# A change to a kernel

A Trainium2 kernel in raw Bass. Each change is traced through the code before it is run; then its result is given, and at the end why.

## The inputs

From the reference program:

~~~python
kernel_name = 'mk_prb_d1_jaxref_r4_513f70'
~~~

The reference program's inputs, by name, type and shape:

~~~text
L0_attn_x: float32 [1, 2048, 512]
L0_attn_slope_rate: float32 [16, 1, 1]
L0_attn_W_qkvu: float32 [2048, 512]
L0_attn_W_out: float32 [512, 512]
L0_ffn_w_router: float32 [512]
L0_ffn_wq: float32 [512, 2048]
L0_ffn_bq: float32 [2048]
L0_ffn_wk: float32 [512, 1024]
L0_ffn_bk: float32 [1024]
L0_ffn_wv: float32 [512, 1024]
L0_ffn_bv: float32 [1024]
L0_ffn_wo: float32 [2048, 512]
L0_ffn_w_gate: float32 [512, 2048]
L0_ffn_w_up: float32 [512, 2048]
L0_ffn_w_down: float32 [2048, 512]
L0_ffn_ln1_w: float32 [512]
L0_ffn_ln2_w: float32 [512]
~~~

## The kernel

This version passes the check below. Parts that the changes do not touch are left out, as marked.

~~~python
import concourse.bass as bass
from concourse import mybir
from contextlib import ExitStack
P = 128
N_TOK, DM = 2048, 512
NH, DH = 16, 32
NK = DM // P
GROUP = 256
G = N_TOK // GROUP
CH = GROUP // P
N_TILES = N_TOK // P
SEL = N_TOK // 8
NS = SEL // P
FH, FKV, FD = 16, 8, 128
FF = 2048
NPROJ = 8
PER_SLOT = NPROJ // CH
XT_AHEAD = 4
LN_AHEAD = 5
NX = 3
NBASE = 6
def build(nc, x, WT, WoT, s_hid, s_row, s_head, w_router, wq, bq, wk, bk, wv, bv, wo, w_gate, w_up,
          w_down, ln1, ln2, rope, scores, out):
    f32, f32r, bf16, i32 = mybir.dt.float32, mybir.dt.float32r, mybir.dt.bfloat16, mybir.dt.int32
    ALU, ACT = mybir.AluOpType, mybir.ActivationFunctionType
    V, S, T, Q = nc.vector, nc.scalar, nc.tensor, nc.gpsimd
# ... lines 27 to 32 left out
    with ctx:
        def sb(name, shape, dt=f32, c=ctx):
            return c.enter_context(nc.sbuf_tensor(name, shape, dt))
        ident = sb("ident", [P, P])
        tri = sb("tri", [P, P], bf16)
        below = sb("below", [P, P], bf16)
        above = sb("above", [P, P], bf16)
        ones_sq = sb("ones_sq", [P, P], bf16)
        XX = sb("XX", [P, 2 * NX, DM])
        small = sb("small", [P, 200])
        taken = [0]
        def col(n):
            taken[0] += n
            assert taken[0] <= 200
            return small[:, taken[0] - n:taken[0]]
# ... lines 48 to 51 left out
        score_all, n_ge, n_gt, n_eq, rank, chosen, place, before = (col(N_TILES) for _ in range(8))
        stats = sb("stats", [P, NX, 6])
        mv = sb("mv", [P, NX, 2])
        chosen_b = sb("chosen_b", [P, N_TILES], bf16)
# ... lines 56 to 65 left out
        KT, QT, UT = (sb(n, [P, 2, NK, GROUP], f32, ca) for n in ("KT", "QT", "UT"))
        VT = sb("VT", [P, 2, CH, DM], f32, ca)
        BASE = sb("BASE", [P, NBASE, DM], f32, ca)
# ... lines 69 to 73 left out
        DEC = sb("DEC", [P, NH, P], f32, ca)
        QD = sb("QD", [P, NK, P], f32, ca)
        KD = sb("KD", [P, DM], f32, ca)
        A = sb("A", [P, NH, P], f32, ca)
        state, state_dec, kv_new = (sb(n, [P, NK, P], f32, ca) for n in ("state", "state_dec", "kv_new"))
        BM = sb("BM", [P, P], f32, ca)
        ca.close()
        raw_qkvu = [m[:].rearrange("p b k m -> p (b k m)").rearrange("p (k n) -> p k n", k=NK)
                    for m in (KT, QT, VT, UT)]
        raw_wo = A[:].rearrange("p (k h) m -> p k (h m)", k=NK)
        X, XN = XX[:, 0:NX, :], XX[:, NX:, :]
        s_bc = XX[:, 0:4, :].rearrange("p c d -> p (c d)")
        seen = XX[:, 4:6, :].rearrange("p c d -> p (c d)").bitcast(bf16)
        one_hot = s_bc.bitcast(bf16).rearrange("p (n s) -> p n s", n=N_TILES)
        lag = BASE[:, NBASE - 1, 0:P]
        ahead = BASE[:, NBASE - 1, P:2 * P]
        cb = ExitStack()
        raw = [sb(f"raw{i}", [P, 4, DM], f32, cb) for i in range(2)]
        whi = [sb(f"whi{i}", [P, 4, DM], f32r, cb) for i in range(3)]
# ... lines 93 to 95 left out
        CS = sb("CS", [P, 2, SEL], f32, cb)
        bvb = sb("bvb", [P, FKV * FD], f32, cb)
        bqk = sb("bqk", [P, FKV + FH], f32, cb)
# ... lines 99 to 108 left out
        SM, PR = (sb(n, [P, 3 * P], f32, cb) for n in ("SM", "PR"))
        PN = sb("PN", [P, 2, 3 * P], f32, cb)
# ... lines 111 to 118 left out
        def wide(w):
            return lambda i: w.rearrange("(k p) n -> p k n", p=P)[:, :, i * DM:(i + 1) * DM]
        def tall(w):
            return lambda i: w.rearrange("(h p) n -> p h n", p=P)[:, 4 * i:4 * i + 4, :]
# ... lines 123 to 129 left out
        STEPS = FH + 3
        units_of_step = {0: (8, 9), 1: (10,), 2: (11,), 4: (12,), 6: (13,), 9: (14,), 11: (15,)}
        def kq_unit(h):
            return 9 + h // 2 if h >= 4 else 6
        def kq_count(u):
            return sum(units[n][0][0] != "V" for n in range(u + 1))
        rank_in = {(N_TILES - 4, 0): (0, 3), (N_TILES - 4, 1): (3, 6), (N_TILES - 3, 0): (6, 9),
                   (N_TILES - 3, 1): (9, 12), (N_TILES - 2, 0): (12, 14), (N_TILES - 2, 1): (14, N_TILES)}
        split_after = {0: "Q2", 2: "O1", 6: "Q3", 7: "O2", 10: "O3", 12: "G0", 15: "U0"}
        B = [ctx.enter_context(nc.psum_tensor(f"bank{i}", [P, 512], f32)) for i in range(8)]
        def xt_bank(M):
            return B[6] if M == 1 else B[5]
        def tiles4(ap):
            return ap.rearrange("p (k m) -> p k m", k=4)
        def sems(names):
            return [ctx.enter_context(nc.semaphore(n)) for n in names.split()]
        class Chain:
            def __init__(self, eng, done):
                self.eng, self.done, self.n = eng, done, 0
            def link(self, ins):
                self.n += 1
                ins.then_inc(self.done, 1)
                self.eng.wait_ge(self.done, self.n)
        x_in = sems("x_in_0 x_in_1 x_in_2")
        const_in, sbc_in, score_out = sems("const_in sbc_in score_out")
# ... lines 155 to 157 left out
        part_in, picked, scattered = sems("part_in picked scattered")
        consts, slopes_ok, iota_ok, masks_ok, tok_ok, lag_ok = sems("consts slopes_ok iota_ok masks_ok tok_ok lag_ok")
        decays_ok, dec_ok, bm_ok, causal_ok = sems("decays_ok dec_ok bm_ok causal_ok")
        w_hi, w_lo, w_lo_pool = sems("w_hi w_lo w_lo_pool")
        var_ok, sd_ln_ok, xn_ok, score_ok, base_ok = sems("var_ok sd_ln_ok xn_ok score_ok base_ok")
        xt_ps, xt_hi, xt_lo, proj_ps, proj_sb = sems("xt_ps xt_hi xt_lo proj_ps proj_sb")
        k_hi, q_hi, k_lo, q_lo, q_dec, kt_ps, k_dec = sems("k_hi q_hi k_lo q_lo q_dec kt_ps k_dec")
        s_ps, masked, inter_ps, kv_ps, kv_masked, pv_ps = sems("s_ps masked inter_ps kv_ps kv_masked pv_ps")
        state_dk, state_ok, uo_ok, sq_ok, uo_hi, uo_lo = sems("state_dk state_ok uo_ok sq_ok uo_hi uo_lo")
        rms_ps, sd_o_ok, out_ps, final_ok = sems("rms_ps sd_o_ok out_ps final_ok")
        rank_ok, cnt_ps, oh_ok, idx_ps, idx_ok = sems("rank_ok cnt_ps oh_ok idx_ps idx_ok")
        dve_chain, pool_chain = sems("dve_chain pool_chain")
        fw_hi, fw_lo = sems("fw_hi fw_lo")
        var_s_ok, sd_s_ok, hs_ok, ht_ps, tab_ps = sems("var_s_ok sd_s_ok hs_ok ht_ps tab_ps")
        cs_ok, ht_hi, ht_lo = sems("cs_ok ht_hi ht_lo")
        unit_ps, unit_b, staged_ok, unit_hi, unit_lo = sems("unit_ps unit_b staged_ok unit_hi unit_lo")
        sc_ps, sm_ok, exp_ok, pn_ok, pt_ps, pt_hi, pt_lo = sems("sc_ps sm_ok exp_ok pn_ok pt_ps pt_hi pt_lo")
# ... lines 175 to 177 left out
        def last_use(b):
            if b < 0:
                return unit_ps, 0
            k, i = order[b][0], int(order[b][1])
            if k in "KVQ":
                return unit_ps, [u for u, (name, _) in enumerate(units) if name == order[b]][-1] + 1
            return {"O": (wo_ps, 4 * i + 4), "G": (g_ps, 2 * i + 2), "U": (u_ps, 2 * i + 2),
                    "D": (down_ps, i + 1)}[k]
        def proj_tiles(N):
            group = N // CH + 1
            return [NPROJ * group + PER_SLOT * (N % CH) + i for i in range(PER_SLOT)] if group < G else []
# ... lines 189 to 191 left out
        def _(sp):
            def load_x(M):
                if M >= NX:
                    sp.wait_ge(base_ok, M - NX + 1)
                sp.dma_start(X[:, M % NX, :], x_t[M]).then_inc(x_in[M % NX], 16)
            def load_block(b):
                k = order[b]
                if b >= 2:
                    sp.wait_ge(fw_hi, b - 1), sp.wait_ge(fw_lo, b - 1)
                sp.dma_start(raw[b % 2][:], source[k[0]](int(k[1]))).then_inc(raw_in[b % 2], 16)
            def store(N):
                sp.wait_ge(final_ok, N + 1)
                sp.dma_start(out_t[N], BASE[:, N % NBASE, :]).then_inc(stored[N % 2], 16)
            load_x(0)
            load_x(1)
            for n, q in enumerate((1, 0, 2, 3)):
                sp.dma_start(raw_qkvu[n], WT_v[:, :, q * DM:(q + 1) * DM]).then_inc(w_raw[n], 16)
                if n == 0:
                    load_x(2)
                    for dst, src in ((wr_b[:], w_router.partition_broadcast(P)), (shid, s_hid),
                                     (KD[:], s_row.partition_broadcast(P)), (shead, s_head.partition_broadcast(P))):
                        sp.dma_start(dst, src).then_inc(const_in, 16)
            sp.dma_start(raw_wo, WoT_v).then_inc(w_raw[4], 16)
            load_x(NX), load_x(NX + 1)
            for N in slots_of_chunks:
                M = N + LN_AHEAD
                if N >= 2:
                    store(N - 2)
                if M < N_TILES:
                    if M + 2 < N_TILES and M + 2 > NX + 1:
                        load_x(M + 2)
                    if M % 4 == 3:
                        sp.wait_ge(score_ok, M + 1)
                        sp.dma_start(scores_t[:, M - 3:M + 1], score_all[:, M - 3:M + 1],
                                     allow_slow_non_contiguous=True).then_inc(score_out, 16)
                if N == N_TILES - XT_AHEAD:
                    sp.wait_ge(score_out, 16 * N_TILES // 4)
                    sp.wait_ge(xt_ps, N_TILES), sp.wait_ge(base_ok, N_TILES)
                    sp.dma_start(s_bc, scores.partition_broadcast(P)).then_inc(sbc_in, 16)
                if N == N_TILES - CH:
                    sp.wait_ge(proj_ps, NPROJ * G)
                    load_block(0)
                    load_block(1)
                    sp.dma_start(bqk[:, 0:FKV], bk).then_inc(part_in, 16)
                    sp.dma_start(bqk[:, FKV:], bq).then_inc(part_in, 16)
                    sp.dma_start(ln12[:, 0, :], ln1).then_inc(part_in, 16)
                    sp.dma_start(ln12[:, 1, :], ln2).then_inc(part_in, 16)
                    sp.dma_start(bvb[:], bv.partition_broadcast(P)).then_inc(part_in, 16)
                    load_block(2)
            store(N_TILES - 2)
# ... lines 242 to 245 left out
            for c in range(2):
                sp.wait_ge(stored[c], 16 * N_TILES // 2)
        @block.scalar
        def _(act):
            def weights_hi(n):
                act.wait_ge(w_raw[n], 16)
                q = (1, 0, 2, 3, 0)[n]
                dst, src = (Wh[:, :, q * DM:(q + 1) * DM], raw_qkvu[n]) if n < 4 else (Woh[:], raw_wo)
                S.activation(dst, src, ACT.Copy).then_inc(w_hi, 1)
            def ln_sd(first, count):
                act.wait_ge(var_ok, first + count), act.wait_ge(consts, 1)
                s = first % NX
                S.activation(sd_ln[:, s:s + count], mv[:, s:s + count, 1], ACT.Sqrt, bias=eps_ln)\
                    .then_inc(sd_ln_ok, count)
            def xt_high(M):
                act.wait_ge(xt_ps, M + 1)
                act.wait_ge(proj_ps, NPROJ * max(M // CH - 1, 0))
                bank = xt_bank(M)
                S.activation(xTh[:, M // CH % 2, :, M % CH * P:(M % CH + 1) * P], tiles4(bank[:]), ACT.Copy)\
                    .then_inc(xt_hi, 1)
            def evacuate(tile):
                g, i = tile // NPROJ, tile % NPROJ
                name, j = "KQVU"[i // 2], i % 2
                act.wait_ge(proj_ps, tile + 1)
                if j == 0:
                    used = CH * max(g - 1, 0)
                    if name == "K":
                        act.wait_ge(w_lo, 1), act.wait_ge(k_lo, used), act.wait_ge(kt_ps, used), act.wait_ge(k_hi, used)
                    if name == "Q":
                        act.wait_ge(w_lo, 2), act.wait_ge(q_lo, 2 * used), act.wait_ge(q_dec, used)
                        act.wait_ge(q_hi, 2 * used)
                    if name == "V":
                        act.wait_ge(w_lo_pool, 1), act.wait_ge(pv_ps, used), act.wait_ge(kv_ps, used)
                    if name == "U":
                        act.wait_ge(w_lo_pool, 2), act.wait_ge(uo_ok, used)
                if name == "V":
                    dst = VT[:, g % 2, j, :]
                else:
                    dst = {"K": KT, "Q": QT, "U": UT}[name][:, g % 2, 2 * j:2 * j + 2, :].rearrange("p k m -> p (k m)")
                S.activation(dst, B[2 + tile % 2][:], ACT.Silu if name in "KQ" else ACT.Copy).then_inc(proj_sb, 1)
            def k_high(N):
                act.wait_ge(proj_sb, NPROJ * (N // CH) + 2)
                act.wait_ge(s_ps, 2 * N), act.wait_ge(k_lo, N)
                cols = slice(N % CH * P, (N % CH + 1) * P)
                S.activation(kh[:], KT[:, N // CH % 2, :, cols], ACT.Copy).then_inc(k_hi, 1)
            def q_high(N, half):
                act.wait_ge(proj_sb, NPROJ * (N // CH) + 4), act.wait_ge(bm_ok, 1)
                act.wait_ge(s_ps, 2 * N + half), act.wait_ge(q_lo, 2 * N + half)
                cols = slice(N % CH * P, (N % CH + 1) * P)
                for r in range(4):
                    rows = slice(DH * r, DH * r + DH)
                    ins = S.activation(QBh[rows, :, r, :], QT[rows, N // CH % 2, 2 * half:2 * half + 2, cols], ACT.Copy)
                ins.then_inc(q_hi, 1)
            def rms_sd(N):
                act.wait_ge(rms_ps, N + 1)
                act.wait_ge(final_ok, N)
                S.activation(sd_o, B[7][:, 0:1], ACT.Sqrt, scale=1.0 / DM, bias=eps_rms).then_inc(sd_o_ok, 1)
            def decay_tables(part):
                act.wait_ge(iota_ok, 3), act.wait_ge(lag_ok, 1), act.wait_ge(slopes_ok, 1)
                for h in range(part * NH // 2, (part + 1) * NH // 2):
                    S.activation(DEC[:, h, :], lag, ACT.Exp, scale=nshead[:, h:h + 1])
                if part:
                    for k in range(NK):
                        S.activation(QD[:, k, :], ahead, ACT.Exp, scale=nshid[:, k:k + 1])
                    S.activation(bdec, shid, ACT.Exp, scale=-float(P))
                    S.activation(KD[:], KD[:], ACT.Exp, scale=age).then_inc(decays_ok, 1)
            def block_hi(b):
                act.wait_ge(raw_in[b % 2], 16 * (b // 2 + 1))
                act.wait_ge(*last_use(b - 3))
                S.activation(whi[b % 3][:], raw[b % 2][:], ACT.Copy).then_inc(fw_hi, 1)
            act.wait_ge(consts, 1)
            S.activation(sd_ln[:, NX - 1:NX], eps_ln, ACT.Sqrt)
# ... lines 318 to 323 left out
            for N in slots_of_chunks:
                tiles = proj_tiles(N)
                M = N + LN_AHEAD
                if N >= 0:
                    q_high(N, 1)
                if tiles:
                    evacuate(tiles[0])
                if N == -2:
                    weights_hi(2)
                if N == -1:
                    ln_sd(M, 1)
                    k_high(0)
                    q_high(0, 0)
                    evacuate(tiles[1])
# ... lines 338 to 341 left out
                if N >= 1:
                    rms_sd(N - 1)
                if M < N_TILES and N != -1:
                    ln_sd(M, 1)
                if tiles and N != -1:
                    evacuate(tiles[1])
                if 0 <= N < N_TILES - 1:
                    k_high(N + 1)
                    q_high(N + 1, 0)
                if N == -2:
                    weights_hi(3)
                if N + XT_AHEAD < N_TILES and N != -1:
                    xt_high(N + XT_AHEAD)
                if tiles and N != -1:
                    evacuate(tiles[2])
                if N == -2:
                    weights_hi(4)
                if N >= N_TILES - CH:
                    block_hi(N - (N_TILES - CH))
                if N >= 0:
                    act.wait_ge(uo_ok, N + 1)
                    act.wait_ge(rms_ps, N)
                    S.activation(sq[:], tiles4(B[4][:]), ACT.Square).then_inc(sq_ok, 1)
                    act.wait_ge(out_ps, N), act.wait_ge(uo_lo, N)
                    S.activation(uoh[:], uo[:], ACT.Copy).then_inc(uo_hi, 1)
                if tiles:
                    evacuate(tiles[3])
            def norm_sd(n, func_input, scale, bias):
                S.activation(sd_s, func_input, ACT.Sqrt, scale=scale, bias=bias).then_inc(sd_s_ok, 1)
            def hidden_high(n):
                act.wait_ge(ht_ps, n + 1), act.wait_ge(part_in, 16 * 5)
                if n:
                    act.wait_ge(unit_ps, len(units))
                else:
                    act.wait_ge(final_ok, N_TILES)
                for k in range(NK):
                    ins = S.activation(HTh[:, k, :], B[k // 2][:, (k % 2) * SEL:(k % 2 + 1) * SEL], ACT.Copy,
                                       scale=ln12[:, n, k:k + 1])
                    if k % 2:
                        ins.then_inc(ht_hi, 1)
            def unit_bias(u):
                k, p = units[u]
                if k[0] == "V":
                    return
                act.wait_ge(unit_ps, u + 1)
                if u >= 2:
                    act.wait_ge(staged_ok, u - 1)
                for i in range(2):
                    head = 4 * int(k[1]) + 2 * p + i + (FKV if k[0] == "Q" else 0)
                    ins = S.activation(qb[:, u % 2, i, :], B[u % 2][:, i * SEL:(i + 1) * SEL], ACT.Identity,
                                       bias=bqk[:, head:head + 1])
                ins.then_inc(unit_b, 1)
            def unit_dst(u, part):
                k, p = units[u]
                i = int(k[1])
                if k[0] == "V":
                    return (Vh, Vl)[part][:, p, i * DM:(i + 1) * DM]
                dst = ((KRh, KRl) if k[0] == "K" else (QRh, QRl))[part]
                return dst[:, 4 * i + 2 * p:4 * i + 2 * p + 2, :].rearrange("p h m -> p (h m)")
            def unit_high(u):
                act.wait_ge(staged_ok, u + 1)
                S.activation(unit_dst(u, 0), staged[:, u % 2, :], ACT.Copy).then_inc(unit_hi, 1)
            act.wait_ge(var_s_ok, 1)
            norm_sd(0, mv[:, 0:NS, 1], 1.0, eps_ln)
# ... lines 406 to 418 left out
            for h in range(STEPS):
# ... lines 420 to 427 left out
                if 1 <= h <= FH:
                    act.wait_ge(pt_ps, h)
                    if h >= 3:
                        act.wait_ge(ot_ps, h - 2)
                    S.activation(PTh[:, (h - 1) % 2, :], B[4][:, 0:3 * P], ACT.Copy).then_inc(pt_hi, 1)
                if 2 <= h <= FH + 1:
                    act.wait_ge(ot_ps, h - 1)
                    if h >= 4:
                        act.wait_ge(wo_ps, h - 3)
                    S.activation(OTh[:, (h - 2) % 2, :], B[5][:, 0:SEL], ACT.Copy).then_inc(ot_hi, 1)
                for u in units_of_step.get(h, ()):
                    unit_bias(u)
# ... lines 440 to 445 left out
            for j in range(4):
# ... lines 447 to 453 left out
                for p in range(2):
                    m = 2 * j + p
                    act.wait_ge(mt_ok, m + 1)
                    S.activation(QRh[:, 2 * m:2 * m + 2, :].rearrange("p h m -> p (h m)"), staged[:, m % 2, :],
                                 ACT.Copy).then_inc(mt_hi, 1)
                for b in range(block_of[f"G{j}"] + 4, (block_of[f"G{j + 1}"] if j < 3 else len(order)) + 3):
                    if b < len(order):
                        block_hi(b)
        @block.vector
        def _(dve):
# ... lines 464 to 467 left out
            def ln_stats(M):
                s = M % NX
                dve.wait_ge(x_in[s], 16 * (M // NX + 1))
                dve.wait_ge(xn_ok, max(M - NX + 1, 0))
                ch.link(V.bn_stats(stats[:, s, :], X[:, s, :]))
                V.bn_aggr(mv[:, s, :], stats[:, s, :]).then_inc(var_ok, 1)
            def ln_norm(M):
                s = M % NX
                dve.wait_ge(sd_ln_ok, M + 1)
                ch.link(V.reciprocal(rstd[:, s:s + 1], sd_ln[:, s:s + 1]))
                if M >= NX:
                    dve.wait_ge(xt_ps, M - NX + 1), dve.wait_ge(base_ok, M - NX + 1)
                V.tensor_scalar(XN[:, s, :], X[:, s, :], mv[:, s, 0:1], rstd[:, s:s + 1], ALU.subtract,
                                ALU.mult).then_inc(xn_ok, 1)
            def router(M):
                dve.wait_ge(const_in, 64), dve.wait_ge(xn_ok, M + 1)
                V.tensor_tensor_reduce(out=kv_new[:].rearrange("p k m -> p (k m)"), in0=XN[:, M % NX, :], in1=wr_b[:],
                                       scale=1.0, scalar=0.0, op0=ALU.mult, op1=ALU.add,
                                       accum_out=score_all[:, M:M + 1]).then_inc(score_ok, 1)
            def xt_low(M):
                at = slice(M % CH * P, (M % CH + 1) * P)
                dve.wait_ge(xt_hi, M + 1)
                V.tensor_tensor(xTl[:, M // CH % 2, :, at], tiles4(xt_bank(M)[:]), xTh[:, M // CH % 2, :, at].bitcast(f32),
                                ALU.subtract).then_inc(xt_lo, 1)
            def weights_lo(n):
                dve.wait_ge(w_hi, n + 1)
                q = (1, 0, 2, 3, 0)[n]
                dst, hi, src = (Wl[:, :, q * DM:(q + 1) * DM], Wh[:, :, q * DM:(q + 1) * DM], raw_qkvu[n]) \
                    if n < 4 else (Wol[:], Woh[:], raw_wo)
                V.tensor_tensor(dst, src, hi.bitcast(f32), ALU.subtract).then_inc(w_lo, 1)
            def rank_tokens(first, last):
                if first == 0:
                    dve.wait_ge(sbc_in, 16), dve.wait_ge(score_ok, N_TILES)
                    ch.link(V.memset(n_ge, 0.0))
                for n in range(first, last):
                    me = score_all[:, n:n + 1]
                    if n:
                        ch.link(V.tensor_scalar(seen[:, 0:n * P], s_bc[:, 0:n * P], me, None, ALU.is_ge, ALU.add,
                                                accum_out=n_ge[:, n:n + 1]))
                    ch.link(V.tensor_scalar(seen[:, n * P:], s_bc[:, n * P:], me, None, ALU.is_gt, ALU.add,
                                            accum_out=n_gt[:, n:n + 1]))
                    ch.link(V.scalar_tensor_tensor(out=seen[:, 0:P], in0=s_bc[:, n * P:(n + 1) * P], scalar=me,
                                                   in1=below[:], op0=ALU.is_equal, op1=ALU.mult,
                                                   accum_out=n_eq[:, n:n + 1]))
                if last < N_TILES:
                    return
                ch.link(V.tensor_tensor(rank, n_ge, n_gt, ALU.add))
                ch.link(V.tensor_tensor(rank, rank, n_eq, ALU.add))
                V.tensor_scalar(chosen, rank, float(SEL), None, ALU.is_lt)
                V.tensor_scalar(chosen_b[:], rank, float(SEL), None, ALU.is_lt).then_inc(rank_ok, 1)
            def place_tokens():
                dve.wait_ge(cnt_ps, 1), dve.wait_ge(rank_ok, 1)
                ch.link(V.tensor_copy(n_gt, B[5][:, N_TILES:2 * N_TILES]))
                ch.link(V.tensor_tensor_scan(before, n_gt, n_ge, 0.0, ALU.add, ALU.bypass))
                ch.link(V.tensor_tensor(before, before, n_gt, ALU.subtract))
                ch.link(V.tensor_tensor(place, B[5][:, 0:N_TILES], before, ALU.add))
                ch.link(V.tensor_scalar(n_eq, chosen, -float(N_TOK), float(N_TOK), ALU.mult, ALU.add))
                ch.link(V.tensor_tensor(place, place, n_eq, ALU.add))
                for n in range(N_TILES):
                    ins = V.tensor_scalar(one_hot[:, n, :], slots[:], place[:, n:n + 1], None, ALU.is_equal)
                ins.then_inc(oh_ok, 1)
            def token_indices():
                dve.wait_ge(idx_ps, 1)
                ch.link(V.tensor_copy(idx_f[:], B[5][:, 0:2 * NS]))
                for t in range(NS):
                    ins = V.scalar_tensor_tensor(out=idx[:, t:t + 1], in0=idx_f[:, 2 * t + 1:2 * t + 2],
                                                 scalar=float(P), in1=idx_f[:, 2 * t:2 * t + 1], op0=ALU.mult,
                                                 op1=ALU.add)
                ins.then_inc(idx_ok, 1)
            def q_low(N, half):
                dve.wait_ge(q_hi, 2 * N + half + 1), dve.wait_ge(s_ps, 2 * N + half)
                cols = slice(N % CH * P, (N % CH + 1) * P)
                for r in range(4):
                    rows = slice(DH * r, DH * r + DH)
                    ins = V.tensor_tensor(QBl[rows, :, r, :], QT[rows, N // CH % 2, 2 * half:2 * half + 2, cols],
                                          QBh[rows, :, r, :].bitcast(f32), ALU.subtract)
                ins.then_inc(q_lo, 1)
            def mask(N, half):
                dve.wait_ge(s_ps, 2 * N + half + 1), dve.wait_ge(pv_ps, N), dve.wait_ge(dec_ok, 1)
                for b in range(2):
                    heads = slice(8 * half + 4 * b, 8 * half + 4 * b + 4)
                    V.tensor_tensor(A[:, heads, :], tiles4(B[b][:]), DEC[:, heads, :], ALU.mult).then_inc(masked, 1)
            def state_part(N):
                dve.wait_ge(kv_ps, N + 1), dve.wait_ge(bm_ok, 1)
                dve.wait_ge(score_ok, min(N + LN_AHEAD + 1, N_TILES)), dve.wait_ge(state_ok, N)
                V.tensor_tensor(kv_new[:], tiles4(B[6][:]), BM[:].unsqueeze(1).to_broadcast([P, NK, P]), ALU.mult)\
                    .then_inc(kv_masked, 1)
            def final(N):
                dve.wait_ge(out_ps, N + 1), dve.wait_ge(sd_o_ok, N + 1)
                ch.link(V.reciprocal(r_o, sd_o))
                dve.wait_ge(base_ok, N + 1)
                V.scalar_tensor_tensor(out=BASE[:, N % NBASE, :], in0=B[7][:], scalar=r_o, in1=BASE[:, N % NBASE, :],
                                       op0=ALU.mult, op1=ALU.add).then_inc(final_ok, 1)
            for M in range(CH):
                ln_stats(M)
# ... lines 563 to 571 left out
            V.tensor_scalar(nshead, shead, -1.0, None, ALU.mult)
            V.tensor_scalar(nshid, shid, -1.0, None, ALU.mult).then_inc(slopes_ok, 1)
            dve.wait_ge(iota_ok, 3)
            V.tensor_scalar(lag, lag, 0.0, None, ALU.max).then_inc(lag_ok, 1)
            for M in range(NX):
                router(M)
                dve.wait_ge(score_ok, M + 1)
            ch.link(V.memset(BM[:], 0.0))
            for r in range(4):
# ... lines 581 to 583 left out
            V.memset(state[:], 0.0).then_inc(bm_ok, 1)
            dve.wait_ge(bm_ok, 1)
            for N in slots_of_chunks:
                M = N + LN_AHEAD
                if M < N_TILES:
                    ln_stats(M)
                if (N, 0) in rank_in:
                    rank_tokens(*rank_in[N, 0])
                if N == N_TILES - 1:
                    place_tokens()
                if N >= 0:
                    mask(N, 0)
                if 0 <= N < N_TILES - 1:
                    dve.wait_ge(kt_ps, N + 1), dve.wait_ge(kv_ps, N)
                    V.tensor_tensor(kdec[:], B[5][:], KD[:], ALU.mult).then_inc(k_dec, 1)
                if N >= 0:
                    q_low(N, 1)
                if N == -1:
                    q_low(0, 0)
                if (N, 1) in rank_in:
                    rank_tokens(*rank_in[N, 1])
                if N == N_TILES - 1:
                    token_indices()
                if M < N_TILES:
                    ln_norm(M)
                    dve.wait_ge(state_ok, max(N, 0))
                    router(M)
                    if N < 0:
                        dve.wait_ge(score_ok, M + 1)
                if N >= 0:
                    mask(N, 1)
                    if N >= 1:
                        final(N - 1)
                    if N < N_TILES - 1:
                        q_low(N + 1, 0)
                        state_part(N)
                if N + XT_AHEAD < N_TILES:
                    xt_low(N + XT_AHEAD)
                if N == -2:
                    weights_lo(4)
                if N == -1:
                    dve.wait_ge(decays_ok, 1), dve.wait_ge(masks_ok, 3)
                    V.tensor_tensor(DEC[:], DEC[:], tri[:].unsqueeze(1).to_broadcast([P, NH, P]), ALU.mult)\
                        .then_inc(dec_ok, 1)
                if N >= 0:
                    at = slice(N % CH * P, (N % CH + 1) * P)
                    dve.wait_ge(pv_ps, N + 1), dve.wait_ge(uo_hi, N), dve.wait_ge(uo_lo, N)
                    V.tensor_tensor(uo[:], tiles4(B[4][:]), UT[:, N // CH % 2, :, at], ALU.mult).then_inc(uo_ok, 1)
            dve.wait_ge(picked, 16 * 2 * NS)
            def normed(n, src):
                for t in range(NS):
                    ins = V.tensor_tensor_reduce(out=hs[:, t, :], in0=src[:, t, :], in1=src[:, t, :], scale=1.0,
                                                 scalar=0.0, op0=ALU.mult, op1=ALU.add, accum_out=sumsq[:, t:t + 1])
                ins.then_inc(var_s_ok, 1)
                dve.wait_ge(sd_s_ok, n + 2)
                ch.link(V.reciprocal(r_s, sd_s))
                for t in range(NS):
                    ins = V.tensor_scalar(hs[:, t, :], src[:, t, :], r_s[:, t:t + 1], None, ALU.mult)
                ins.then_inc(hs_ok, 1)
            def hidden_low(n):
                for k in range(NK):
                    dve.wait_ge(ht_hi, NK // 2 * n + k // 2 + 1)
                    V.scalar_tensor_tensor(out=HTl[:, k, :], in0=B[k // 2][:, (k % 2) * SEL:(k % 2 + 1) * SEL],
                                           scalar=ln12[:, n, k:k + 1], in1=HTh[:, k, :].bitcast(f32), op0=ALU.mult,
                                           op1=ALU.subtract).then_inc(ht_lo, 1)
            def low_of(dst, src, high, done):
                V.tensor_tensor(dst, src, high.bitcast(f32), ALU.subtract).then_inc(done, 1)
# ... lines 651 to 669 left out
            def stage(u):
# ... lines 671 to 688 left out
                V.tensor_tensor(staged[:, u % 2, :].rearrange("p (a m) -> p a m", a=2), rope1[:], rope2[:],
                                ALU.add).then_inc(staged_ok, 1)
            def unit_low(u):
                k, p = units[u]
                i = int(k[1])
                dve.wait_ge(unit_hi, u + 1)
                if k[0] == "V":
                    low_of(Vl[:, p, i * DM:(i + 1) * DM], staged[:, u % 2, :], Vh[:, p, i * DM:(i + 1) * DM], unit_lo)
                else:
                    hi, lo = (KRh, KRl) if k[0] == "K" else (QRh, QRl)
                    heads = slice(4 * i + 2 * p, 4 * i + 2 * p + 2)
                    low_of(lo[:, heads, :], staged[:, u % 2, :].rearrange("p (a m) -> p a m", a=2), hi[:, heads, :],
                           unit_lo)
# ... lines 702 to 768 left out
            for t in range(NS):
                V.tensor_scalar(hs[:, t, :], ao[:, t, :], gate[:, t:t + 1], None, ALU.mult).then_inc(delta_ok, 1)
        @block.gpsimd
        def _(pool):
# ... lines 773 to 779 left out
            Q.memset(tri[:], 1.0).then_inc(pool_chain, 1)
            Q.memset(below[:], 1.0).then_inc(pool_chain, 1)
            Q.memset(above[:], 1.0).then_inc(pool_chain, 1)
            Q.memset(ones_sq[:], 1.0)
            pool.wait_ge(pool_chain, 4)
# ... lines 785 to 795 left out
            Q.iota(tok2[:, :, 1], pattern=[[1, N_TILES]], base=0, channel_multiplier=0,
                   allow_small_or_imprecise_dtypes=True).then_inc(tok_ok, 1)
            def base(M):
                pool.wait_ge(xn_ok, M + 1)
                if M >= NBASE:
                    pool.wait_ge(stored[M % 2], 16 * ((M - NBASE) // 2 + 1))
                elif M == NBASE - 1:
                    pool.wait_ge(decays_ok, 1)
                Q.tensor_tensor(BASE[:, M % NBASE, :], X[:, M % NX, :], XN[:, M % NX, :], ALU.add)\
                    .then_inc(base_ok, 1)
            def weights_lo(n):
                pool.wait_ge(w_hi, n + 1)
                Q.tensor_tensor(Wl[:, :, n * DM:(n + 1) * DM], raw_qkvu[n], Wh[:, :, n * DM:(n + 1) * DM].bitcast(f32),
                                ALU.subtract).then_inc(w_lo_pool, 1)
            def q_decayed(N):
                pool.wait_ge(inter_ps, N), pool.wait_ge(decays_ok, 1), pool.wait_ge(proj_sb, NPROJ * (N // CH) + 4)
                Q.tensor_tensor(qdec[:], QT[:, N // CH % 2, :, N % CH * P:(N % CH + 1) * P], QD[:], ALU.mult)\
                    .then_inc(q_dec, 1)
            def state_decayed(N):
                pool.wait_ge(state_ok, N), pool.wait_ge(bm_ok, 1)
                Q.tensor_tensor(state_dec[:], state[:], bdec.unsqueeze(2).to_broadcast([P, NK, P]), ALU.mult)\
                    .then_inc(state_dk, 1)
            def new_state(N):
                pool.wait_ge(kv_masked, N + 1), pool.wait_ge(state_dk, N + 1)
                Q.tensor_tensor(state[:], kv_new[:], state_dec[:], ALU.add).then_inc(state_ok, 1)
            def k_low(N):
                pool.wait_ge(k_hi, N + 1)
                Q.tensor_tensor(kl[:], KT[:, N // CH % 2, :, N % CH * P:(N % CH + 1) * P], kh[:].bitcast(f32),
                                ALU.subtract).then_inc(k_lo, 1)
            def uo_low(N):
                pool.wait_ge(uo_hi, N + 1), pool.wait_ge(out_ps, N)
                Q.tensor_tensor(uol[:], uo[:], uoh[:].bitcast(f32), ALU.subtract).then_inc(uo_lo, 1)
            def gather():
                pool.wait_ge(idx_ok, 1)
                for t in range(NS):
                    for dst, src in ((xs[:, t, :], x), (tab[:, t * 2 * FD:(t + 1) * 2 * FD], rope)):
                        Q.indirect_dma_start(out=dst, out_offset=None, in_=src,
                                             in_offset=bass.IndirectOffsetOnAxis(ap=idx[:, t:t + 1], axis=0))\
                            .then_inc(picked, 16)
            def block_lo(b):
                pool.wait_ge(fw_hi, b + 1)
                pool.wait_ge(*last_use(b - 3))
                Q.tensor_tensor(wlo[b % 3][:], raw[b % 2][:], whi[b % 3][:].bitcast(f32), ALU.subtract)\
                    .then_inc(fw_lo, 1)
# ... lines 840 to 873 left out
            for t in range(NS):
                pool.wait_ge(delta_ok, t + 1)
                Q.indirect_dma_start(out=out, out_offset=bass.IndirectOffsetOnAxis(ap=idx[:, t:t + 1], axis=0),
                                     in_=hs[:, t, :], in_offset=None, compute_op=ALU.add).then_inc(scattered, 16)
            pool.wait_ge(scattered, 16 * NS)
        @block.tensor
        def _(pe):
            def split_matmuls(dst, lhs, rhs, first, last):
                (lh, ll), (rh, rl) = lhs, rhs
                T.matmul(dst, lh, rh, start=first, stop=False)
                T.matmul(dst, lh, rl, start=False, stop=False)
                return T.matmul(dst, ll, rh, start=False, stop=last)
            def transposed(M):
                pe.wait_ge(xn_ok, M + 1), pe.wait_ge(masks_ok, 1)
                if M >= 2:
                    pe.wait_ge(xt_lo, M), pe.wait_ge(k_dec, max(M - XT_AHEAD + 1, 0))
                for k in range(NK):
                    ins = T.transpose(xt_bank(M)[:, k * P:(k + 1) * P], XN[:, M % NX, k * P:(k + 1) * P], ident[:])
                ins.then_inc(xt_ps, 1)
            def nothing(step):
                pass
            def project(tile, beside=nothing):
# ... lines 896 to 909 left out
                for step in range(steps):
# ... lines 911 to 922 left out
                    if step == steps - 1:
                        ins.then_inc(proj_ps, 1)
                    beside(step)
            def score(N, half):
                pe.wait_ge(k_hi, N + 1), pe.wait_ge(q_hi, 2 * N + half + 1)
                pe.wait_ge(k_lo, N + 1), pe.wait_ge(q_lo, 2 * N + half + 1)
                pe.wait_ge(masked, 4 * N + 2 * half)
                for b in range(2):
                    j = 2 * half + b
                    ins = split_matmuls(B[b][:], (kh[:, j, :], kl[:, j, :]),
                                        [q[:, b].rearrange("p r m -> p (r m)") for q in (QBh, QBl)], True, True)
                ins.then_inc(s_ps, 1)
            def rms(N, step):
                if step == 2:
                    pe.wait_ge(sq_ok, N + 1), pe.wait_ge(final_ok, N), pe.wait_ge(consts, 1)
                if step % 3 == 2:
                    k = step // 3
                    ins = T.matmul(B[7][:, 0:1], sq[:, k, :], ones1, start=k == 0, stop=k == NK - 1)
                    if k == NK - 1:
                        ins.then_inc(rms_ps, 1)
            def project_out(N):
                pe.wait_ge(uo_hi, N + 1), pe.wait_ge(uo_lo, N + 1), pe.wait_ge(sd_o_ok, N + 1), pe.wait_ge(w_lo, 3)
                for k in range(NK):
                    ins = split_matmuls(B[7][:], (uoh[:, k, :], uol[:, k, :]), (Woh[:, k, :], Wol[:, k, :]),
                                        k == 0, k == NK - 1)
                ins.then_inc(out_ps, 1)
            def inside(N, step):
                if step == 2:
                    pe.wait_ge(masked, 4 * N + 4)
                if step % 3 == 2:
                    j = step // 3
                    for r in range(4):
                        h = 4 * j + r
                        ins = T.matmul(B[4][DH * r:DH * r + DH, j * P:(j + 1) * P],
                                       VT[:, N // CH % 2, N % CH, DH * h:DH * h + DH], A[:, h, :], start=False,
                                       stop=True, skip_group_check=True)
                    if j == NK - 1:
                        ins.then_inc(pv_ps, 1)
            transposed(0)
            transposed(1)
            for N in slots_of_chunks:
# ... lines 964 to 1002 left out
                if N >= 1:
                    project_out(N - 1)
                pe.wait_ge(proj_sb, NPROJ * (N // CH) + 6)
                if N < N_TILES - 1:
                    pe.wait_ge(k_dec, N + 1), pe.wait_ge(kv_masked, N)
                    for j in range(NK):
                        cols = slice(j * P, (j + 1) * P)
                        ins = T.matmul(B[6][:, cols], kdec[:, cols], VT[:, buf, N % CH, cols], start=True, stop=True)
                    ins.then_inc(kv_ps, 1)
                if N + XT_AHEAD < N_TILES:
                    transposed(N + XT_AHEAD)
                if tiles:
                    project(tiles[2], lambda step: inside(N, step))
                    project(tiles[3])
                else:
                    for step in range(3 * NK):
                        inside(N, step)
                if N == N_TILES - 2:
                    pe.wait_ge(rank_ok, 1), pe.wait_ge(tok_ok, 1), pe.wait_ge(k_dec, N + 1)
                    T.matmul(B[5][:, 0:N_TILES], above[:], chosen_b[:], start=True, stop=True)
                    T.matmul(B[5][:, N_TILES:2 * N_TILES], ones_sq[:], chosen_b[:], start=True, stop=True)\
                        .then_inc(cnt_ps, 1)
            for step in range(3 * NK):
                rms(N_TILES - 1, step)
            project_out(N_TILES - 1)
            def block_ready(b):
                pe.wait_ge(fw_hi, b + 1), pe.wait_ge(fw_lo, b + 1)
            def hidden_transposed(n):
                pe.wait_ge(hs_ok, n + 1)
                pe.wait_ge(masked, 4 * N_TILES)
                if n == 0:
                    pe.wait_ge(final_ok, N_TILES)
                for k in range(NK):
                    for t in range(NS):
                        at = (k % 2) * SEL + t * P
                        ins = T.transpose(B[k // 2][:, at:at + P], hs[:, t, k * P:(k + 1) * P], ident[:])
                ins.then_inc(ht_ps, 1)
            def pair(bank, b, p):
                for i in range(2):
                    cols = slice((2 * p + i) * P, (2 * p + i + 1) * P)
                    for k in range(NK):
                        ins = split_matmuls(bank[:, i * SEL:(i + 1) * SEL], (whi[b % 3][:, k, cols], wlo[b % 3][:, k, cols]),
                                            (HTh[:, k, :], HTl[:, k, :]), k == 0, k == NK - 1)
                return ins
# ... lines 1047 to 1074 left out
            for h in range(STEPS):
# ... lines 1076 to 1093 left out
                if 2 <= h <= FH + 1:
# ... lines 1095 to 1100 left out
                    split_matmuls(B[5][:, P:SEL], (Vh[:, 1, cols], Vl[:, 1, cols]),
                                  (PTh[:, g % 2, SEL:], PTl[:, g % 2, SEL:]), False, True).then_inc(ot_ps, 1)
                if h >= 3:
                    g = h - 3
# ... lines 1105 to 1115 left out
            def gate_up(j):
                for k, done, first in (("G", g_ps, 0), ("U", u_ps, 2)):
                    b = block_of[f"{k}{j}"]
                    block_ready(b)
                    for p in range(2):
                        m = 2 * j + p
                        if m >= 2:
                            pe.wait_ge(sg_ok if k == "G" else mt_ok, m - 1)
                        ins = pair(B[first + m % 2], b, p)
                        ins.then_inc(done, 1)
# ... lines 1126 to 1143 left out
_NAMES = ("w_router", "wq", "bq", "wk", "bk", "wv", "bv", "wo", "w_gate", "w_up", "w_down")
def kernel(**inputs):
# ... lines 1146 to 1148 left out
    W = {k: np.asarray(v) for k, v in inputs.items()}
# ... lines 1150 to 1165 left out
    args = {n[3:]: nc.dram_tensor(n, a.shape, mybir.dt.from_np(a.dtype), kind="ExternalInput").ap()
            for n, a in data.items()}
    scores = nc.dram_tensor("scores", [N_TOK], mybir.dt.float32).ap()
    out = nc.dram_tensor("out", [N_TOK, DM], mybir.dt.float32, kind="ExternalOutput").ap()
# ... lines 1170 to 1173 left out
~~~

## The check

Each version is built for the chip and then run in the instruction-level simulator with its race detector on. The run must end, and the outputs must be finite and agree with the reference within bounds. A version can fail by a data race, a semaphore race, a deadlock, NaN or inf, wrong values, a read of memory that it has not written, or a refusal by the build. The simulator fills memory that was never written with NaN and refuses most reads of bytes that still belong to an earlier tile.

## Change 1, to the kernel above

~~~diff
--- before.py
+++ after.py
@@ -83,7 +83,14 @@
         raw_wo = A[:].rearrange("p (k h) m -> p k (h m)", k=NK)
         X, XN = XX[:, 0:NX, :], XX[:, NX:, :]
         s_bc = XX[:, 0:4, :].rearrange("p c d -> p (c d)")
-        seen = XX[:, 4:6, :].rearrange("p c d -> p (c d)").bitcast(bf16)
+        ties = XX[:, 4:6, :].rearrange("p c d -> p (c d)").bitcast(bf16)
+        cm = ExitStack()
+        sb("weights_there", [P, NK * 5 * DM * 2], f32, cm)
+        marks0 = sb("marks0", [P, N_TOK], bf16, cm)
+        sb("odd_groups_there", [P, NK * GROUP], f32, cm)
+        marks1 = sb("marks1", [P, N_TOK], bf16, cm)
+        cm.close()
+        above_me = [marks0[:], marks1[:]]
         one_hot = s_bc.bitcast(bf16).rearrange("p (n s) -> p n s", n=N_TILES)
         lag = BASE[:, NBASE - 1, 0:P]
         ahead = BASE[:, NBASE - 1, P:2 * P]
@@ -133,8 +140,9 @@
             return 9 + h // 2 if h >= 4 else 6
         def kq_count(u):
             return sum(units[n][0][0] != "V" for n in range(u + 1))
-        rank_in = {(N_TILES - 4, 0): (0, 3), (N_TILES - 4, 1): (3, 6), (N_TILES - 3, 0): (6, 9),
-                   (N_TILES - 3, 1): (9, 12), (N_TILES - 2, 0): (12, 14), (N_TILES - 2, 1): (14, N_TILES)}
+        rank_in = {(N_TILES - 4, 0): (0, 1), (N_TILES - 4, 1): (2, 3), (N_TILES - 4, 2): (4, 5),
+                   (N_TILES - 3, 0): (6, 7), (N_TILES - 3, 1): (8, 9), (N_TILES - 3, 2): (10, 11),
+                   (N_TILES - 2, 0): (12, 13), (N_TILES - 2, 1): (14, 15)}
         split_after = {0: "Q2", 2: "O1", 6: "Q3", 7: "O2", 10: "O3", 12: "G0", 15: "U0"}
         B = [ctx.enter_context(nc.psum_tensor(f"bank{i}", [P, 512], f32)) for i in range(8)]
         def xt_bank(M):
@@ -165,6 +173,7 @@
         s_ps, masked, inter_ps, kv_ps, kv_masked, pv_ps = sems("s_ps masked inter_ps kv_ps kv_masked pv_ps")
         state_dk, state_ok, uo_ok, sq_ok, uo_hi, uo_lo = sems("state_dk state_ok uo_ok sq_ok uo_hi uo_lo")
         rms_ps, sd_o_ok, out_ps, final_ok = sems("rms_ps sd_o_ok out_ps final_ok")
+        compared, tied, counted = sems("compared tied counted")
         rank_ok, cnt_ps, oh_ok, idx_ps, idx_ok = sems("rank_ok cnt_ps oh_ok idx_ps idx_ok")
         dve_chain, pool_chain = sems("dve_chain pool_chain")
         fw_hi, fw_lo = sems("fw_hi fw_lo")
@@ -296,6 +305,11 @@
                     rows = slice(DH * r, DH * r + DH)
                     ins = S.activation(QBh[rows, :, r, :], QT[rows, N // CH % 2, 2 * half:2 * half + 2, cols], ACT.Copy)
                 ins.then_inc(q_hi, 1)
+            def count_marks(tiles):
+                for n in tiles:
+                    act.wait_ge(compared, n + 1)
+                    S.activation(above_me[n % 2], above_me[n % 2], ACT.Copy, accum_out=n_ge[:, n:n + 1])\
+                        .then_inc(counted, 1)
             def rms_sd(N):
                 act.wait_ge(rms_ps, N + 1)
                 act.wait_ge(final_ok, N)
@@ -328,6 +342,7 @@
                     q_high(N, 1)
                 if tiles:
                     evacuate(tiles[0])
+                count_marks(rank_in.get((N, 0), ()))
                 if N == -2:
                     weights_hi(2)
                 if N == -1:
@@ -345,6 +360,7 @@
                     ln_sd(M, 1)
                 if tiles and N != -1:
                     evacuate(tiles[1])
+                count_marks(rank_in.get((N, 1), ()))
                 if 0 <= N < N_TILES - 1:
                     k_high(N + 1)
                     q_high(N + 1, 0)
@@ -356,6 +372,7 @@
                     evacuate(tiles[2])
                 if N == -2:
                     weights_hi(4)
+                count_marks(rank_in.get((N, 2), ()))
                 if N >= N_TILES - CH:
                     block_hi(N - (N_TILES - CH))
                 if N >= 0:
@@ -495,24 +512,24 @@
                 dst, hi, src = (Wl[:, :, q * DM:(q + 1) * DM], Wh[:, :, q * DM:(q + 1) * DM], raw_qkvu[n]) \
                     if n < 4 else (Wol[:], Woh[:], raw_wo)
                 V.tensor_tensor(dst, src, hi.bitcast(f32), ALU.subtract).then_inc(w_lo, 1)
-            def rank_tokens(first, last):
-                if first == 0:
-                    dve.wait_ge(sbc_in, 16), dve.wait_ge(score_ok, N_TILES)
-                    ch.link(V.memset(n_ge, 0.0))
-                for n in range(first, last):
+            def compare(tiles):
+                for n in tiles:
                     me = score_all[:, n:n + 1]
+                    marks = above_me[n % 2]
+                    if n == 0:
+                        dve.wait_ge(sbc_in, 16), dve.wait_ge(score_ok, N_TILES)
+                        dve.wait_ge(proj_ps, NPROJ * (G - 1))
+                    if n >= 2:
+                        dve.wait_ge(counted, n - 1)
                     if n:
-                        ch.link(V.tensor_scalar(seen[:, 0:n * P], s_bc[:, 0:n * P], me, None, ALU.is_ge, ALU.add,
-                                                accum_out=n_ge[:, n:n + 1]))
-                    ch.link(V.tensor_scalar(seen[:, n * P:], s_bc[:, n * P:], me, None, ALU.is_gt, ALU.add,
-                                            accum_out=n_gt[:, n:n + 1]))
-                    ch.link(V.scalar_tensor_tensor(out=seen[:, 0:P], in0=s_bc[:, n * P:(n + 1) * P], scalar=me,
-                                                   in1=below[:], op0=ALU.is_equal, op1=ALU.mult,
-                                                   accum_out=n_eq[:, n:n + 1]))
-                if last < N_TILES:
-                    return
-                ch.link(V.tensor_tensor(rank, n_ge, n_gt, ALU.add))
-                ch.link(V.tensor_tensor(rank, rank, n_eq, ALU.add))
+                        V.tensor_scalar(marks[:, 0:n * P], s_bc[:, 0:n * P], me, None, ALU.is_ge)
+                    V.tensor_scalar(marks[:, n * P:], s_bc[:, n * P:], me, None, ALU.is_gt).then_inc(compared, 1)
+                    V.scalar_tensor_tensor(out=ties[:, n * P:(n + 1) * P], in0=s_bc[:, n * P:(n + 1) * P], scalar=me,
+                                           in1=below[:], op0=ALU.is_equal, op1=ALU.mult,
+                                           accum_out=n_eq[:, n:n + 1]).then_inc(tied, 1)
+            def choose_tokens():
+                dve.wait_ge(counted, N_TILES), dve.wait_ge(tied, N_TILES)
+                ch.link(V.tensor_tensor(rank, n_ge, n_eq, ALU.add))
                 V.tensor_scalar(chosen, rank, float(SEL), None, ALU.is_lt)
                 V.tensor_scalar(chosen_b[:], rank, float(SEL), None, ALU.is_lt).then_inc(rank_ok, 1)
             def place_tokens():
@@ -587,8 +604,7 @@
                 M = N + LN_AHEAD
                 if M < N_TILES:
                     ln_stats(M)
-                if (N, 0) in rank_in:
-                    rank_tokens(*rank_in[N, 0])
+                compare(rank_in.get((N, 0), ()))
                 if N == N_TILES - 1:
                     place_tokens()
                 if N >= 0:
@@ -600,8 +616,7 @@
                     q_low(N, 1)
                 if N == -1:
                     q_low(0, 0)
-                if (N, 1) in rank_in:
-                    rank_tokens(*rank_in[N, 1])
+                compare(rank_in.get((N, 1), ()))
                 if N == N_TILES - 1:
                     token_indices()
                 if M < N_TILES:
@@ -612,6 +627,8 @@
                         dve.wait_ge(score_ok, M + 1)
                 if N >= 0:
                     mask(N, 1)
+                    if N == N_TILES - 2:
+                        choose_tokens()
                     if N >= 1:
                         final(N - 1)
                     if N < N_TILES - 1:
@@ -625,6 +642,7 @@
                     dve.wait_ge(decays_ok, 1), dve.wait_ge(masks_ok, 3)
                     V.tensor_tensor(DEC[:], DEC[:], tri[:].unsqueeze(1).to_broadcast([P, NH, P]), ALU.mult)\
                         .then_inc(dec_ok, 1)
+                compare(rank_in.get((N, 2), ()))
                 if N >= 0:
                     at = slice(N % CH * P, (N % CH + 1) * P)
                     dve.wait_ge(pv_ps, N + 1), dve.wait_ge(uo_hi, N), dve.wait_ge(uo_lo, N)
@@ -1009,6 +1027,11 @@
                         cols = slice(j * P, (j + 1) * P)
                         ins = T.matmul(B[6][:, cols], kdec[:, cols], VT[:, buf, N % CH, cols], start=True, stop=True)
                     ins.then_inc(kv_ps, 1)
+                if N == N_TILES - 2:
+                    pe.wait_ge(rank_ok, 1), pe.wait_ge(tok_ok, 1), pe.wait_ge(k_dec, N + 1)
+                    T.matmul(B[5][:, 0:N_TILES], above[:], chosen_b[:], start=True, stop=True)
+                    T.matmul(B[5][:, N_TILES:2 * N_TILES], ones_sq[:], chosen_b[:], start=True, stop=True)\
+                        .then_inc(cnt_ps, 1)
                 if N + XT_AHEAD < N_TILES:
                     transposed(N + XT_AHEAD)
                 if tiles:
@@ -1017,11 +1040,6 @@
                 else:
                     for step in range(3 * NK):
                         inside(N, step)
-                if N == N_TILES - 2:
-                    pe.wait_ge(rank_ok, 1), pe.wait_ge(tok_ok, 1), pe.wait_ge(k_dec, N + 1)
-                    T.matmul(B[5][:, 0:N_TILES], above[:], chosen_b[:], start=True, stop=True)
-                    T.matmul(B[5][:, N_TILES:2 * N_TILES], ones_sq[:], chosen_b[:], start=True, stop=True)\
-                        .then_inc(cnt_ps, 1)
             for step in range(3 * NK):
                 rms(N_TILES - 1, step)
             project_out(N_TILES - 1)
~~~

### Trace

1. Hunks in order.
 - Allocations: `seen` becomes `ties`. A stack `cm`, opened after `ca.close()`, adds a spacer, `marks0`, a spacer and `marks1`, and is closed before `cb` opens.
 - `rank_in` now lists tile pairs over slots 12 to 14, with a third place (N, 2).
 - New semaphores `compared`, `tied`, `counted`.
 - ACT: `count_marks` sums marks in place into `n_ge`, at three places per slot.
 - DVE: `rank_tokens` becomes `compare` and `choose_tokens`. The `n_ge` memset and the `n_gt` counts go.
 - PE: the two count matmuls into `B[5]` move ahead of `inside(14, ...)`.

2. Arithmetic. For n=0 the marks are `is_gt` over all 2048. For n=5, columns 0:640 are `is_ge` and 640: are `is_gt`. For n=15, 0:1920 and 1920:. The ACT sum equals the old `n_ge + n_gt`, a sum of 0/1 values in fp32, so exact. `rank = n_ge + n_eq` matches. `place_tokens` still copies into `n_gt` before reading it, and `n_ge` is filled in all 16 columns. Each operand is SBUF on DVE or ACT, with an fp32 accumulator output. The values close.

3. Do marks buffers get reused too early? `compare` n=2 waits `counted` >= 1 (tile 0 summed), n=3 waits 2, n=15 waits 14. ACT reads tile n after `compared` n+1. The first part of the marks has no increment of its own, but it precedes the second on the same strict FIFO queue. Closed by `dve.wait_ge(counted, n - 1)`.

4. Deadlock, slot 12. DVE compares 0 and 1 with no `counted` wait. ACT sums them after `evacuate(56)`. DVE reaches compare 2 after `q_low(12, 1)`, needing `counted` 1. At (12,2), compare 4 needs 3 and compare 5 needs 4; tiles 2 and 3 were summed at (12,1). The ACT wait on `uo_ok` 13 follows its sums of 4 and 5, and DVE issues both compares before the product. No cycle in the printed lines.

5. Deadlock, slot 14. Compare 12 needs 11 and compare 13 needs 12, summed in slot 13. Compare 14 and 15 need 13 and 14, summed right after `q_high(14, 1)`. `choose_tokens` needs 16, which comes after `rms_sd(13)`, needing `rms_ps` 14 and `final_ok` 13. `final(12)` ran in slot 13. PE then waits `rank_ok`. `mask(14, 1)` precedes `choose_tokens` and needs `s_ps` 30 and `pv_ps` 14, neither given by `inside(14)`. The score and rms calls of slot 14 are in left-out lines (964 to 1002); nothing printed makes them need the moved matmuls. `B[5]` is released by `k_dec` 15. It closes.

6. Which bytes are the marks, on the `ca` side? The first spacer is 4·5·512·2·4 = 81920 bytes: Wh and Wl (65536) and Woh and Wol (16384). `marks0` is 81920 to 86016, the second spacer 86016 to 90112, `marks1` 90112 to 94208. The declarations are left out (lines 56 to 65), but the spacer names and 4096-byte sizes say that xTh and xTl follow, 8192 bytes each, with `marks0` and `marks1` on their even-group halves. Group 6 is the last even one; `proj_ps` 56 = 8·7 means it has been projected. Group 7 uses the odd halves. That side closes on `dve.wait_ge(proj_ps, NPROJ * (G - 1))`.

7. What of the `cb` side, which begins at the same base? `raw` takes 2·8192 = 16384, `whi` 3·8192 reaches 40960. `wlo[b % 3]` needs 24576 more; if it stands next it reaches 65536, exactly where Wh and Wl end. Blocks 0 and 1 may then land while Woh and Wol stay in use, since `project_out(15)` reads them after the slots.

8. In slot 14 SP, after `sp.wait_ge(proj_ps, NPROJ * G)`, also loads `bqk`, `ln12` and `bvb`. Where may these lie? `CS` (2048 bytes), `bvb` (4096) and `bqk` (96) come after `raw`, `whi` and lines 93 to 95. `bvb` cannot lie over Woh and Wol at 65536 to 81920, for these are live past slot 14 and the SP wait does not cover them. What `proj_ps` 64 does release is exactly the weights of the projection and xTh/xTl, 81920 to 98304. So `bvb` and `bqk` naturally stand in the xT region, and with a 16384-byte filler `CS` is at 81920 to 83968 and `bvb` at 83968 to 88064, over the second half of `marks0`.

9. Could they miss both marks? The free gaps within xT are 86016 to 90112 and 94208 to 98304, 4096 bytes each. `bvb` plus the adjacent `bqk` is 4192 bytes, which fits in neither gap. They miss only if the left-out declarations order things otherwise, or put them past xTl. That remains unseen, but the known liveness points to an overlap.

10. Is the DMA ordered with the marks? SP's slot 14 waits before the constant loads are `store(12)` (`final_ok` 13) and `proj_ps` 64, met at the end of PE's slot 13. No SP wait names `counted` or `compared` before the `bvb` load. `load_block(0)` and `load_block(1)` carry no fw wait. Tiles 12 to 15 are compared and summed in slot 14 on DVE and ACT, with `choose_tokens` late in it. The `bvb` write therefore runs beside DVE writes and ACT reads of `marks0` and `marks1`. Before the change `seen` was in `XX`, away from `cb`, so this ordering was not needed. No semaphore that would order the load after the marks is waited on here by SP.

11. Remaining places. `ties` slices run n·128 to 2048 bf16, which fits two XX slots; `sbc_in` follows `xt_ps` 16 and `base_ok` 16, and `score_ok` 16 is waited, so XN is dead. `one_hot` is written after `choose_tokens`, whose waits on `tied` 16 and `counted` 16 cover every read of `s_bc`. Each new semaphore has one incrementing engine with in-order increments, so no semaphore race.

12. Weighing. Arithmetic, waits and slot order hold. The riskiest new access is the marks in memory that `cb` takes over in slot 14: the `bvb`/`bqk` loads are gated by `proj_ps` 64 alone, while the marks are in use to the end of ranking. The placement is inferred, not printed. A data race is forecast, flagged before any wrong value; should the left-out layout avoid the marks, the version would pass.

Verdict before the run: it fails with a data race (chance of passing: 35 in 100).

### Result

The version failed with a data race.

~~~text
RaceCondition: Single-core race (core 0)
WRITE(bqk) without proper synchronization with prior op WRITE(marks1) which is Activation instruction #304, but this WRITE is only synchronized with Activation instructions through #294. The current op is SDMA packets on HWDGE queue of SP (qSPDynamicHW) engines 0,1,2,3,4,5,6,7,8,9,10,11,12,13,14,15 (#45 on engine 0).
Prior Instruction I-1007 : ACT Activation wait:S[compared]>=12 out=[dt.bfloat16@marks1_set:[[2048, 128], [1, 2048]], dt.float32@small_set+83:[[200, 128], [1, 1]]] in=[dt.bfloat16@marks1_set:[[2048, 128], [1, 2048]], 0, 1, 0] func=ActivationFunctionType.Copy  update:S[counted]++1
Current Instruction I-131 :  SP DMACopy out=[dt.float32@bqk_set:[[24, 128], [1, 8]]] in=[dt.float32@in_bk_set:[[8, 128], [1, 8]]] queue=qSPDynamicHW mode=Copy oob_is_err=True cce_op=AluOpType.bypass single_packet=False ant_dge_precooked=True  update:S[part_in]+=16
~~~

## Trying a fix

Step 10 found this fault. The write of `bqk`, gated by `proj_ps` 64, meets ACT #304, the in-place sum of tile 11 in `marks1` (`compared` >= 12), while SP is ordered only through #294. SP must wait for all 16 sums before the constant loads.

~~~diff
--- before.py
+++ after.py
@@ -242,4 +242,5 @@
                     load_block(0)
                     load_block(1)
+                    sp.wait_ge(counted, N_TILES)
                     sp.dma_start(bqk[:, 0:FKV], bk).then_inc(part_in, 16)
                     sp.dma_start(bqk[:, FKV:], bq).then_inc(part_in, 16)
~~~

`counted` 16 follows every ACT sum, and each sum waited for the DVE marks through `compared`, so the loads of `bqk`, `ln12` and `bvb` come after both. Blocks 0 and 1 are issued earlier, so `block_hi(0)` still gets its data; the sums need nothing that SP issues later, so no cycle shows. The main risks are a left-out line touching the marks, or a fault in the moved `B[5]` matmuls that the race hid. Chance of passing: 85 in 100.

The patched version passed the check.

The run confirms that `counted` 16 orders the constant loads after the marks, with no deadlock; it was not run on a chip. The patch cures the fault. It gives up the overlap of those loads with slot 14's ranking; `load_block(2)` already needed `fw_hi` 1, issued after the sums. A wait for `rank_ok` 1, which follows the sums, would order the loads too.

## Why change 1 failed

The rule is that memory taken over by a later stack is free only once its last reader and writer have finished. It comes from the message and the code. Before the change the marks, `seen`, lay in `XX`, outside `cb`, so SP's wait on `proj_ps` was enough. The DMA page of the Trainium skill adds that a semaphore wait happens on the issuing sequencer before dispatch. On a chip the same order is open: a late sum or mark write could spoil the biases, or an early load the count (not run).

The trace in hindsight. The forecast was right. Steps 8 and 10 decided it: a load of `cb` gated by `proj_ps` 64 beside marks still in use. Step 8 guessed the layout from left-out lines, and its placing of `bvb` at 83968 to 88064 is false: `bqk` is declared right after `bvb`, so it would then start near 88064, below `marks1` at 90112, while the message puts `bqk` on `marks1`. Step 10 says "Tiles 12 to 15 are compared and summed in slot 14", which is true, but the reported sum is tile 11, of slot 13. Step 6 also rested on unseen declarations. The result settles step 9's doubt: the load does not miss both marks. Steps 4 and 5 left parts of PE's slot unseen; the patched version shows no deadlock there.

To carry over. When a scratch buffer moves into memory that a later allocation stack reuses, list every load or other write into that later stack that can run while the scratch is in use, and check that its waits cover the last read and write of the scratch, not only of the tensors that were there before.
